# Adaptive-norm transformer block with attention, selective scan and routed feed-forward

A Trainium2 kernel in raw Bass, and a series of changes to it. Each change is traced through the code, then its result is given.

The kernel runs a block of causal attention, a selective scan and a routed low-rank feed-forward layer over 32 batches in raw engine programs. Each engine walks its own list in `ORDER`, in which a sign shifts a step to the previous or next batch, so that several batches overlap. PE fills three shared PSUM banks chosen by `PLACE`, and `Bank.fill` makes it wait until the bank's last contents have been read. The scan has 64 steps a batch: Pool fills a ring of eight `state` slots, ACT makes decays in three banks, DVE scans, DVE or Pool multiplies by C, and PE adds the result. Semaphores with cumulative counts per batch order all of it, the DMA loads that SP issues included.

## The inputs

The reference program's inputs, by name, type and shape:

~~~text
L0_attn_x: float32 [32, 512, 256]
L0_attn_ln1_w: float32 [256]
L0_attn_ln1_b: float32 [256]
L0_attn_ln2_w: float32 [256]
L0_attn_ln2_b: float32 [256]
L0_attn_q_w: float32 [256, 256]
L0_attn_q_b: float32 [256]
L0_attn_k_w: float32 [256, 256]
L0_attn_k_b: float32 [256]
L0_attn_v_w: float32 [256, 256]
L0_attn_v_b: float32 [256]
L0_attn_o_w: float32 [256, 256]
L0_attn_o_b: float32 [256]
L0_attn_in_proj_w: float32 [256, 1024]
L0_attn_conv_w: float32 [512, 4]
L0_attn_conv_b: float32 [512]
L0_attn_x_proj_w: float32 [512, 48]
L0_attn_dt_w: float32 [16, 512]
L0_attn_dt_b: float32 [512]
L0_attn_A_log: float32 [512, 16]
L0_attn_D_param: float32 [512]
L0_attn_ssm_out_w: float32 [512, 256]
L0_attn_mix_weight: float32 [256]
L0_attn_ffn_w1: float32 [256, 1024]
L0_attn_ffn_b1: float32 [1024]
L0_attn_ffn_w2: float32 [1024, 256]
L0_attn_ffn_b2: float32 [256]
L0_ffn_base_w: float32 [256, 256]
L0_ffn_base_b: float32 [256]
L0_ffn_lora_A: float32 [8, 256, 16]
L0_ffn_lora_B: float32 [8, 16, 256]
L0_ffn_router_w: float32 [8, 256]
L0_ffn_router_b: float32 [8]
L0_c: float32 [32, 256]
L0_wmod: float32 [256, 1536]
~~~

## The kernel

This version passes the check below. Parts that the changes do not touch are left out, as marked.

~~~python
from contextlib import ExitStack
import concourse.bass as bass
from concourse import mybir
ALU = mybir.AluOpType
ACT = mybir.ActivationFunctionType
F32 = mybir.dt.float32
BF16 = mybir.dt.bfloat16
AX_X = mybir.AxisListType.X
B, L, D = 32, 512, 256
P = 128
TB = L // P
KT = D // P
H, HD = 16, 16
G = 4
NG = H // G
DI = 2 * D
J = DI // P
N = 16
R = 16
K_CONV = 4
FF = 4 * D
FT = FF // P
E, LR = 8, 16
EPS = 1e-5
LORA_SCALE = 2.0
SOFTPLUS_CAP = 80.0
JP = 2
UNITS = N * J // JP
SCANS = UNITS * JP
PASSES = J // JP
PASS = SCANS // PASSES
BANKS = 3
DECAYS = 3
DECAY_BANK = [e % DECAYS for e in range(SCANS)]
if DECAYS == 3:
    DECAY_BANK[-1] = 1
RING = 8
BC_SLOTS = 4
POOL_C = [e for e in range(SCANS) if e // JP % 4 == 3]
DVE_C = [e for e in range(SCANS) if e not in POOL_C]
Q_PART = [0, 0, 1, 1, 2, 0]
K_PART = [0, 1, 0, 1, 0, 2]
TERMS = len(Q_PART)
QK_LOADS = 7
QK_SET = [0, 1, 2, 1]
QK_ROWS = TERMS * HD
MASKED = -1e30
class Signal:
    def __init__(self, sem, per):
        self.sem, self.per = sem, per
class Batch:
    def __init__(self, reg, off):
        self.reg, self.off = reg, off
    @property
    def index(self):
        return self.off if self.reg is None else self.reg * 2 + self.off
    def next(self, n=1):
        return Batch(self.reg, self.off + n)
    def at(self, signal, n=None):
        n = signal.per if n is None else n
        fixed = self.off * signal.per + n
        return fixed if self.reg is None else self.reg * (2 * signal.per) + fixed
    def wait(self, engine, signal, n=None):
        engine.wait_ge(signal.sem, self.at(signal, n))
    def wait_last(self, engine, signal, n=None):
        n = signal.per if n is None else n
        if self.reg is None and self.off == 0:
            return
        engine.wait_ge(signal.sem, self.next(-1).at(signal, n))
class Bank:
    def __init__(self):
        self.last = None
    def fill(self, pe, b, freed_by, n):
        if self.last is not None:
            before, signal, count = self.last
            before.wait(pe, signal, count)
        self.last = b, freed_by, n
    def into_loop(self, reg):
        b, signal, n = self.last
        self.last = Batch(reg, b.off), signal, n
        self.entry = b.off, signal, n
    def out_of_loop(self, turns):
        b, signal, n = self.last
        assert self.entry == (b.off - 2, signal, n)
        self.last = Batch(None, b.off + turns - 2), signal, n
def adaln_block(nc: bass.Bass, d, out):
    ctx = ExitStack()
    with ctx:
        def sb(name, shape, dt=F32):
            return ctx.enter_context(nc.sbuf_tensor(name, shape, dt))
        def pb(name):
            return ctx.enter_context(nc.psum_tensor(name, [P, 512], F32))
        def sem(name):
            return ctx.enter_context(nc.semaphore(name))
        def sig(name, per):
            return Signal(sem(name), per)
        def dram(name, shape, dt=F32):
            return nc.dram_tensor(name, shape, dt).ap()
# ... lines 99 to 113 left out
        w_la = sb("w_la", [P, KT, E * LR])
        w_lb = sb("w_lb", [P, D])
        w_rt = sb("w_rt", [P, KT, E])
        ident = sb("ident", [P, P])
        identb = sb("identb", [P, P], BF16)
        mask_qk = sb("mask_qk", [P, P], BF16)
        A = sb("A", [P, J, N])
        D_par = sb("D_par", [P, J])
        conv_w = sb("conv_w", [P, J, K_CONV])
        conv_b = sb("conv_b", [P, J])
        dt_b = sb("dt_b", [P, J])
        ln1 = sb("ln1", [P, 2, KT])
        ln2 = sb("ln2", [P, 2, KT])
# ... lines 127 to 149 left out
        def stats_tiles(name):
            return (sb(name + "_st", [P, TB, 6]), sb(name + "_mv", [P, TB, 2]), sb(name + "_rs", [P, TB]))
        lns = [stats_tiles(f"ln{n}") for n in range(4)]
        REGION = 12288
        region = sb("region", [P, REGION])
        at = [0]
        def view(words, dt=F32):
            v = region[:, at[0]:at[0] + words]
            at[0] += words
            assert at[0] <= REGION
            return v if dt == F32 else v.bitcast(dt)
# ... lines 161 to 173 left out
        def gT(b):
            return scan_in[:, b.off % 2].rearrange("p a j t -> p (a j) t")
        def ygT(b):
            return dts[:, b.off % 2]
        def nrm(b):
            return us[:, b.off % 2, 0:2].rearrange("p a (t f) -> p (a t) f", f=D)
        def ax(b):
            return us[:, b.off % 2, 2].rearrange("p (t f) -> p t f", t=TB)
        def axT(b):
            return us[:, b.off % 2, 3]
# ... lines 184 to 236 left out
        pp_ok = sig("pp_ok", len(POOL_C))
        def product_after(e):
            return (pp_ok, POOL_C.index(e) + 1) if e in POOL_C else (p_ok, DVE_C.index(e) + 1)
        def decay_read_after(e):
            return (s_ok, e + 1) if e in POOL_C else product_after(e)
        z_ps, z_raw, z_ok = sig("z_ps", TB), sig("z_raw", TB), sig("z_ok", 1)
        qks_in = [sig(f"qks_in{s}", QK_SET.count(s) * QK_LOADS * 16) for s in range(3)]
        s_ps, mx_ok = sig("s_ps", 12 * NG), sig("mx_ok", 11 * NG)
        nm_ok, mr_ok, mrow_in = sig("nm_ok", NG), sig("mr_ok", 2 * NG), sig("mrow_in", 32 * NG)
        t_ps, p_exp, pv_ok = sig("t_ps", H * TB), sig("p_exp", H * TB), sig("pv_ok", NG * TB)
        o_ev, ot_ps, rd_ok, on_ok = sig("o_ev", NG), sig("ot_ps", NG), sig("rd_ok", NG), sig("on_ok", NG)
        at_ps, at_ok, op_ps, x1p_in, x1p_ok = (sig("at_ps", KT), sig("at_ok", KT), sig("op_ps", 2),
                                               sig("x1p_in", 16), sig("x1p_ok", 2))
        gated = sig("gated", PASSES * TB // 2)
# ... lines 251 to 254 left out
        xr_in, modg_in, modf_in, x2_ok = sig("xr_in", 16), sig("modg_in", 32), sig("modf_in", 16), sig("x2_ok", 2)
        n3, h3_ps, h3_ok = sig("n3", TB), sig("h3_ps", KT), sig("h3_ok", KT)
        rt_ps, rt_c, ex_ok, ew_ok = sig("rt_ps", 1), sig("rt_c", 7), sig("ex_ok", 1), sig("ew_ok", 4)
        la_ps, ax_ok, axt_ps, axt_ok = sig("la_ps", 1), sig("ax_ok", 1), sig("axt_ps", 1), sig("axt_ok", 1)
        out_ps, o_sum, o_gb, o_fin, out_done = (sig("out_ps", 2), sig("o_sum", 2), sig("o_gb", 1),
                                                sig("o_fin", 1), sig("out_done", 16))
        block = ctx.enter_context(nc.Block())
        def last_of_attention(b, eng):
            b.wait(eng, op_ps)
        def drive(eng, order, step, banks=()):
            def turn(b, first, last):
                for name, shift in order:
                    if not (first and shift < 0 or last and shift > 0):
                        step(name, b.next(shift))
# ... lines 269 to 285 left out
        def parity(b):
            return b.off % 2
        @block.sync
        def _(sp):
            n_loads = [0]
            def load(dst, src):
                n_loads[0] += 1
                sp.dma_start(dst, src).then_inc(w_loaded, 16)
            sp.wait_ge(built, CLEARED)
            load(c_raw[0:B, :], d["c"])
            load(w_mod, d["wmod"].rearrange("(k p) n -> p k n", p=P))
# ... lines 297 to 331 left out
            assert n_loads[0] == N_LOADS, n_loads[0]
            sp.wait_ge(dve_c, MODS_DONE)
            sp.dma_start(ones_d.rearrange("o h t -> o (h t)"), ones_b[0:2, :]).then_inc(ones_stored, 16)
            sp.wait_ge(ones_stored, 16)
            sp.dma_start(mod_rows, mods[0:B, :]).then_inc(mod_stored, 16)
            sp.dma_start(mod_cols.rearrange("b p c -> p b c"), mod_t).then_inc(mod_stored, 16)
            sp.wait_ge(mod_stored, 32)
            sp.wait_ge(dve_c, DVE_SETUP)
            for s in range(3):
                sp.dma_start(Ks[s][QK_ROWS:QK_ROWS + 2], ones_d).then_inc(ones_in, 16)
            def bc_row(b, k, row):
                slot = k % BC_SLOTS
                before, last = (b, k - BC_SLOTS) if k >= BC_SLOTS else (b.next(-1), k - BC_SLOTS + UNITS)
                if before.reg is not None or before.off >= 0:
                    e = JP * last + JP - 1
                    if row == 0:
                        before.wait(sp, b_ok, e + 1)
                    else:
                        before.wait(sp, *product_after(e))
                sp.dma_start(bc[:, slot, row], bc_d[b.index, k // N, row * N + k % N].partition_broadcast(P))\
                  .then_inc(bc_in[row][slot], 16)
            def step(name, b):
                if name[:2] in ("rb", "rc"):
                    bc_row(b, int(name[2:]), int(name[1] == "c"))
                elif name == "load":
                    b.wait_last(sp, hres_out)
                    sp.dma_start(xt[:], d["x"][b.index].rearrange("(t p) f -> p t f", p=P)).then_inc(x_in.sem, 16)
                    sp.dma_start(mod_a[:].rearrange("p a f -> p (a f)"),
                                 mod_rows[b.index, 0:2 * D].partition_broadcast(P)).then_inc(moda_in.sem, 16)
                elif name == "l1a":
                    b.wait(sp, h_made)
                    sp.dma_start(hres_d[b.index].rearrange("(t p) f -> p t f", p=P), xt[:]).then_inc(hres_out.sem, 16)
                elif name[:2] == "qk":
                    n = int(name[2])
                    b.wait(sp, qk_s, 4 * n + 4)
                    sp.dma_start(qk_d[b.index, n // 2, :, (n % 2) * P:(n % 2 + 1) * P].rearrange("c p t -> p c t"),
                                 qkp[:]).then_inc(qk_out.sem, 16)
                elif name == "xp":
                    b.wait(sp, xp_ok)
                    sp.dma_start(bc_d[b.index, 0], dbc[R:R + 2 * N, :]).then_inc(bc_out.sem, 16)
                    b.wait_last(sp, t_ps, G * TB)
                    sp.dma_start(bc_d[b.index, 1], dbc[R:R + 2 * N, :]).then_inc(bc_out.sem, 16)
                elif name[:2] == "ld":
                    g = int(name[2])
                    s = QK_SET[g]
                    if g == 0:
                        b.wait(sp, qk_out)
                    elif g == 3:
                        b.wait(sp, t_ps, 2 * G * TB)
                    else:
                        b.wait_last(sp, t_ps, (4 if g == 1 else 3) * G * TB)
                    q_src, k_src = (qk_d[b.index, op, :, g * G * HD:(g + 1) * G * HD]
                                    .rearrange("c (r h) t -> c r (h t)", h=G) for op in range(2))
                    pair = 2 * HD
                    for part in range(2):
                        sp.dma_start(Qs[s][part * pair:(part + 1) * pair],
                                     q_src[part:part + 1].broadcast_to([2, HD, G * L])).then_inc(qks_in[s].sem, 16)
                        sp.dma_start(Ks[s][part * pair:(part + 1) * pair], k_src[0:2]).then_inc(qks_in[s].sem, 16)
                    sp.dma_start(Qs[s][2 * pair:2 * pair + HD], q_src[2]).then_inc(qks_in[s].sem, 16)
                    sp.dma_start(Qs[s][2 * pair + HD:3 * pair], q_src[0]).then_inc(qks_in[s].sem, 16)
                    if g == 0:
                        b.wait(sp, bc_out)
                    sp.dma_start(Ks[s][2 * pair:3 * pair], k_src[0:3:2]).then_inc(qks_in[s].sem, 16)
                elif name[:2] == "mt":
                    g = int(name[2])
                    b.wait(sp, mr_ok, 2 * g + 2)
                    for part in range(2):
                        dst = Qs[QK_SET[g]][QK_ROWS + part:QK_ROWS + part + 1].rearrange("o h (q p) -> o (h q) p", p=P)
                        sp.dma_start(dst, mrow[:, part, :]).then_inc(mrow_in.sem, 16)
                elif name == "x1p":
                    b.wait_last(sp, x2_ok, 1)
                    b.wait(sp, hres_out)
                    sp.dma_start(x1[:], hres_d[b.index].rearrange("(t p) f -> p t f", p=P)).then_inc(x1p_in.sem, 16)
                elif name == "xr":
                    sp.wait_ge(built, CLEARED)
                    b.wait_last(sp, o_fin)
                    last_of_attention(b, sp)
                    sp.dma_start(xr, d["x"][b.index].rearrange("(t p) f -> p t f", p=P)).then_inc(xr_in.sem, 16)
                    for a, col in ((0, 2), (1, 5)):
                        sp.dma_start(mod_g[:, a], mod_rows[b.index, col * D:(col + 1) * D].partition_broadcast(P))\
                          .then_inc(modg_in.sem, 16)
                    sp.dma_start(mod_f[:], mod_cols[b.index]).then_inc(modf_in.sem, 16)
                elif name == "put":
                    b.wait(sp, o_fin)
                    sp.dma_start(out[b.index].rearrange("(t p) f -> p t f", p=P), nrm(b)).then_inc(out_done.sem, 16)
            drive(sp, ORDER["SP"], step)
            sp.wait_ge(out_done.sem, 16 * B)
            sp.wait_ge(hres_out.sem, 16 * B)
            sp.wait_ge(qk_out.sem, 64 * B)
            sp.wait_ge(bc_out.sem, 16 * PASSES * B)
        @block.gpsimd
        def _(pool):
            count = [0]
            def link(ins):
                count[0] += 1
                ins.then_inc(pool_c, 1)
                pool.wait_ge(pool_c, count[0])
            for tile, value in ((c_raw, 0.0), (rt_raw, 0.0), (w_xp[:], 0.0), (w_dt[:], 0.0)):
                nc.gpsimd.memset(tile, value).then_inc(built, 1)
            nc.gpsimd.memset(eps4[:], EPS).then_inc(built, 1)
            nc.gpsimd.memset(mhalf4[:], -0.5).then_inc(built, 1)
            nc.gpsimd.memset(vt[:], 1.0).then_inc(built, 1)
            nc.gpsimd.memset(ones_b, 1.0).then_inc(built, 1)
            link(nc.gpsimd.memset(ident[:], 0.0))
            nc.gpsimd.affine_select(out=ident[:], in_=ident[:], compare_op=ALU.not_equal, fill=1.0,
                                    base=0, pattern=[[-1, P]], channel_multiplier=1).then_inc(built, 1)
            link(nc.gpsimd.memset(mask_f, 0.0))
            nc.gpsimd.affine_select(out=mask_f, in_=mask_f, compare_op=ALU.is_ge, fill=MASKED,
                                    base=0, pattern=[[-1, P]], channel_multiplier=1).then_inc(built, 1)
            def rstd(b, n):
                b.wait(pool, mv[n])
                nc.gpsimd.tensor_tensor(lns[n][2][:], lns[n][1][:, :, 1], eps4[:], ALU.add).then_inc(ve[n].sem, 1)
                b.wait(pool, ve[n])
                nc.gpsimd.tensor_tensor(lns[n][2][:], lns[n][2][:], mhalf4[:], ALU.pow).then_inc(rs[n].sem, 1)
            def row(ap):
                return ap.unsqueeze(1).broadcast_to([P, TB, D])
            def row_in(b, k, row):
                return Signal(bc_in[row][k % BC_SLOTS], 16 * UNITS // BC_SLOTS), 16 * (k // BC_SLOTS + 1)
            def times_c(b, e):
                slot = state[:, e % RING]
                b.wait(pool, s_ok, e + 1)
                b.wait(pool, *row_in(b, e // JP, 1))
                nc.gpsimd.tensor_tensor(slot, slot, bc[:, e // JP % BC_SLOTS, 1, :], ALU.mult).then_inc(pp_ok.sem, 1)
            def fill_state(b, e):
                k = e // JP
                if e == 0:
                    b.wait(pool, u_ok)
                b.wait(pool, *row_in(b, k, 0))
                if e >= RING:
                    b.wait(pool, y_ok, e - RING + 1)
                else:
                    b.wait_last(pool, y_ok, SCANS + e - RING + 1)
                nc.gpsimd.tensor_tensor(state[:, e % RING], us[:, parity(b), k // N * JP + e % JP, :],
                                        bc[:, k % BC_SLOTS, 0, :], ALU.mult).then_inc(b_ok.sem, 1)
            def step(name, b):
                if name[:4] == "fill":
                    fill_state(b, int(name[4:]))
                elif name[:2] == "pc":
                    times_c(b, int(name[2:]))
                elif name == "l0s":
                    rstd(b, 0)
                elif name == "l0a":
                    b.wait(pool, n0)
                    b.wait(pool, moda_in)
                    b.wait_last(pool, xt_ps)
                    nc.gpsimd.tensor_tensor(ht[:], xt[:], row(mod_a[:, 1, :]), ALU.mult).then_inc(h_made.sem, 1)
                elif name == "l0b":
                    b.wait(pool, h_made, 1)
                    nc.gpsimd.tensor_tensor(ht[:], ht[:], row(mod_a[:, 0, :]), ALU.add).then_inc(h_made.sem, 1)
                elif name == "l0c":
                    b.wait(pool, h_made, 2)
                    nc.gpsimd.tensor_tensor(xt[:], ht[:], row(ob_row[:]), ALU.add).then_inc(h_made.sem, 1)
                elif name == "l1s":
                    rstd(b, 1)
                elif name in ("u0", "u1"):
                    par = parity(b)
                    half = slice(int(name[1]) * J // 2, (int(name[1]) + 1) * J // 2)
                    b.wait(pool, dt_ok)
                    nc.gpsimd.tensor_tensor(us[:, par, half], dts[:, par, half], xc[:, half], ALU.mult)\
                      .then_inc(u_ok.sem, 1)
                elif name == "l2s":
                    rstd(b, 2)
                elif name == "f1_0":
                    b.wait(pool, n2)
                    nc.gpsimd.tensor_tensor(x1[:], x1[:], row(f2b_row[:]), ALU.add).then_inc(x1b.sem, 1)
                elif name == "x2":
                    b.wait(pool, r_ok)
                    b.wait(pool, modg_in)
                    b.wait(pool, xr_in)
                    nc.gpsimd.tensor_tensor(nrm(b), x1[:], row(mod_g[:, 0, :]), ALU.mult).then_inc(x2_ok.sem, 1)
                elif name == "x2b":
                    b.wait(pool, x2_ok, 1)
                    nc.gpsimd.tensor_tensor(xr, xr, nrm(b), ALU.add).then_inc(x2_ok.sem, 1)
                elif name == "l3s":
                    rstd(b, 3)
                elif name == "gb":
                    b.wait(pool, o_sum)
                    nc.gpsimd.tensor_tensor(nrm(b), nrm(b), row(mod_g[:, 1, :]), ALU.mult).then_inc(o_gb.sem, 1)
                elif name == "put":
                    b.wait(pool, o_gb)
                    nc.gpsimd.tensor_tensor(nrm(b), nrm(b), xr, ALU.add).then_inc(o_fin.sem, 1)
# ... lines 513 to 515 left out
        def _(act):
# ... lines 517 to 524 left out
            def decay(b, e):
                k = e // JP
                j, n = k // N * JP + e % JP, k % N
                if e == 0:
                    b.wait(act, dt_ok)
                scanned = (DECAY_BANK + DECAY_BANK[:e])[::-1].index(DECAY_BANK[e])
                if scanned < e:
                    b.wait(act, *decay_read_after(e - 1 - scanned))
                else:
                    b.wait_last(act, *decay_read_after(SCANS + e - 1 - scanned))
                act.activation(pD[DECAY_BANK[e]][:], dts[:, parity(b), j], ACT.Exp,
                               scale=A[:, j, n:n + 1]).then_inc(a_ok.sem, 1)
            def step(name, b):
# ... lines 538 to 624 left out
                elif name[:2] == "yt":
                    j = int(name[2])
                    b.wait(act, yt_ps, j + 1)
                    b.wait_last(act, so_ps)
                    act.activation(ygT(b)[:, j], pM[bank_of(name)][:], ACT.Copy).then_inc(yt_ok.sem, 1)
                elif name[:3] == "h2t":
                    k = int(name[3])
# ... lines 632 to 642 left out
                elif name[:3] == "h3t":
# ... lines 644 to 646 left out
                    act.activation(h2T[:, k], pM[bank_of(name)][:], ACT.Identity, scale=mod_f[:, KT + k:KT + k + 1],
                                   bias=mod_f[:, k:k + 1]).then_inc(h3_ok.sem, 1)
                elif name == "route2":
                    b.wait(act, rt_c)
                    act.activation(ew[:], lg[:], ACT.Exp).then_inc(ex_ok.sem, 1)
                elif name == "axt":
                    b.wait(act, axt_ps)
                    act.activation(axT(b), pM[bank_of(name)][:], ACT.Copy).then_inc(axt_ok.sem, 1)
            drive(act, ORDER["ACT"], step)
        @block.tensor
        def _(pe):
            pe.wait_ge(w_loaded, 16 * N_LOADS)
            pe.wait_ge(built, BUILT)
            pe.wait_ge(act_c, 3)
            n_pe = [0]
            def done(ins, read_by):
                n_pe[0] += 1
                ins.then_inc(pe_c, 1)
                pe.wait_ge(dve_c, read_by)
# ... lines 666 to 684 left out
            done(t, MODS_DONE)
            pe.wait_ge(dve_c, DVE_SETUP)
            pe.wait_ge(ones_in, 48)
            banks = [Bank() for _ in range(BANKS)]
            def next_bank(name, b, freed_by, n):
                banks[bank_of(name)].fill(pe, b, freed_by, n)
                return pM[bank_of(name)]
            def y_part(t, jj):
                at_ = t % 2 * JP * P + jj * P
                return pY[t // 2][:, at_:at_ + P]
            def skip_part(b, jp):
                b.wait(pe, xd_ok)
                if jp:
                    b.wait(pe, gated, jp * TB // 2)
                else:
                    b.wait_last(pe, gated)
                for t in range(TB):
                    for jj in range(JP):
                        ins = pe.matmul(y_part(t, jj), xc[:, jp * JP + jj, t * P:(t + 1) * P], ident[:],
                                        is_transpose=True, start=(t % 2 == 0 and jj == 0), stop=False,
                                        skip_group_check=True)
                ins.then_inc(d_done.sem, 1)
            def add(b, e):
                b.wait(pe, *product_after(e))
                for t in range(TB):
                    ins = pe.matmul(y_part(t, e % JP), state[:, e % RING, t * P:(t + 1) * P],
                                    ident[:], is_transpose=True, start=False,
                                    stop=(e % PASS >= PASS - JP), skip_group_check=True)
                ins.then_inc(y_ok.sem, 1)
            def turned(name, src, sig_, b, freed_by, n):
                ps = next_bank(name, b, freed_by, n)
                for t in range(TB):
                    ins = pe.transpose(ps[:, t * P:(t + 1) * P], src(t), ident[:])
                ins.then_inc(sig_.sem, 1)
            def probs_v(b, g, kb):
                if kb == 0:
                    b.wait(pe, v_ok)
                    next_bank(f"pv{g}_0", b, o_ev, g + 1)
                pO = pM[bank_of(f"pv{g}_0")]
                b.wait(pe, p_exp, (g * TB + kb + 1) * G)
                for h in range(G):
                    ins = pe.matmul(pO[32 * h:32 * h + HD + 1, kb * P:L], vt[:, kb, g * G + h, :],
                                    probs[kb % 2][:, h, 0:L - kb * P], start=(kb == 0), stop=(kb == TB - 1),
                                    skip_group_check=True)
                ins.then_inc(pv_ok.sem, 1)
            def step(name, b):
# ... lines 731 to 783 left out
                elif name[:2] == "mx":
                    g, e = int(name[2]), int(name[4:])
                    q, kk = Qs[QK_SET[g]], Ks[QK_SET[g]]
                    if e == 0:
                        b.wait(pe, qks_in[QK_SET[g]], (QK_SET[:g].count(QK_SET[g]) + 1) * QK_LOADS * 16)
                    qb, heads = MAX_FILLS[e]
                    n = (qb + 1) * P
                    ps = next_bank(name, b, mx_ok, 11 * g + e + 1)
                    for s, h in enumerate(heads):
                        pe.matmul(ps[:, s * n:(s + 1) * n], q[0:QK_ROWS, h, qb * P:(qb + 1) * P],
                                  kk[0:QK_ROWS, h, 0:n], start=True, stop=False, skip_group_check=True)
                        ins = pe.matmul(ps[:, (s + 1) * n - P:(s + 1) * n], identb[:], mask_qk[:],
                                        start=False, stop=True, skip_group_check=True)
                    ins.then_inc(s_ps.sem, 1)
                elif name[:2] == "mt":
                    g = int(name[2])
                    b.wait(pe, nm_ok, g + 1)
                    ps = next_bank(name, b, mr_ok, 2 * g + 2)
                    pe.transpose(ps[0:16, 0:P], nmx[:], ident[:]).then_inc(s_ps.sem, 1)
                elif name[:2] == "st":
                    g, kb, h = int(name[2]), int(name[4]), int(name[6])
# ... lines 805 to 811 left out
                    pe.matmul(ps[:, 0:P], mask_qk[:], identb[:], start=False, stop=True,
                              skip_group_check=True).then_inc(t_ps.sem, 1)
                elif name[:2] == "on":
                    g = int(name[2])
                    b.wait(pe, o_ev, g + 1)
                    turned(name, lambda t: oT[:, t * P:(t + 1) * P], ot_ps, b, on_ok, g + 1)
                elif name[:2] == "ot":
# ... lines 819 to 821 left out
                elif name[:2] == "op":
                    n = int(name[2])
                    b.wait(pe, at_ok)
                    ps = next_bank(name, b, x1p_ok, n + 1)
                    for t in range(2):
# ... lines 827 to 868 left out
                elif name == "route":
                    b.wait(pe, h3_ok)
                    ps = next_bank(name, b, rt_c, 1)
                    for t in range(TB):
# ... lines 873 to 899 left out
        def _(dve):
            count = [0]
            def link(ins):
                count[0] += 1
                ins.then_inc(dve_c, 1)
                dve.wait_ge(dve_c, count[0])
            v = nc.vector
            dve.wait_ge(built, BUILT)
            dve.wait_ge(w_loaded, 16 * N_LOADS)
            dve.wait_ge(pe_c, 1)
# ... lines 910 to 933 left out
            link(v.tensor_copy(identb[:], ident[:]))
            for n in range(2):
                for k in range(KT):
                    link(v.tensor_copy(w_qkv[:, n, k].rearrange("p (g r h) -> p g r h", g=NG, h=G),
                                       qk_raw[:, n, k].rearrange("p (g h r) -> p g r h", g=NG, h=G)))
            link(v.tensor_copy(mask_qk[:], mask_f))
            dve.wait_ge(act_c, 1)
            link(v.tensor_scalar(nalpha, alpha, -1.0, 1.0, ALU.mult, ALU.add))
            link(v.tensor_tensor(w_o[:], w_o[:], alpha.unsqueeze(1).broadcast_to([P, KT, D]), ALU.mult))
            link(v.tensor_tensor(ob_row[:], ob_row[:], alpha, ALU.mult))
            link(v.tensor_tensor(w_ssm[:], w_ssm[:], nalpha.unsqueeze(1).broadcast_to([P, J, D]), ALU.mult))
            for bank in pM:
                link(v.memset(bank[:], 0.0))
            assert count[0] == DVE_SETUP, count[0]
            def stats(b, n, src):
                st, mvt, _ = lns[n]
                for t in range(TB):
                    v.bn_stats(st[:, t, :], src[:, t, :]).then_inc(bn[n].sem, 1)
                b.wait(dve, bn[n])
                v.memset(held[:], 0.0)
                for t in range(TB):
                    v.bn_aggr(mvt[:, t, :], st[:, t, :]).then_inc(mv[n].sem, 1)
            def normalise(b, n, dst, src, sig_):
                _, mvt, rst = lns[n]
                b.wait(dve, rs[n])
                for t in range(TB):
                    v.tensor_scalar(dst[:, t, :], src[:, t, :], mvt[:, t, 0:1], rst[:, t:t + 1],
                                    ALU.subtract, ALU.mult).then_inc(sig_.sem, 1)
            def scan(b, e):
                b.wait(dve, b_ok, e + 1)
                b.wait(dve, a_ok, e + 1)
                decay, h = pD[DECAY_BANK[e]][:], state[:, e % RING]
                v.tensor_tensor_scan(h if e in POOL_C else decay, decay, h, 0.0, ALU.mult, ALU.add)\
                 .then_inc(s_ok.sem, 1)
            def times_c(b, e):
                slot = e // JP % BC_SLOTS
                b.wait(dve, s_ok, e + 1)
                b.wait(dve, Signal(bc_in[1][slot], 16 * UNITS // BC_SLOTS), 16 * (e // JP // BC_SLOTS + 1))
                v.tensor_tensor(state[:, e % RING], pD[DECAY_BANK[e]][:], bc[:, slot, 1, :], ALU.mult)\
                 .then_inc(p_ok.sem, 1)
            def step(name, b):
# ... lines 975 to 983 left out
                elif name == "l1s":
                    b.wait(dve, h_made, 2)
                    stats(b, 1, ht)
                elif name == "l1a":
                    b.wait(dve, h_made)
                    normalise(b, 1, ht, ht, n1)
                elif name[:2] == "qk":
# ... lines 991 to 1003 left out
                elif name in ("xs0", "xs1", "xs2", "xs3"):
                    j = int(name[2])
                    b.wait(dve, xs_a, j + 1)
                    for s in range(1, K_CONV):
                        if s > 1:
                            b.wait(dve, xs_c, 3 * j + s - 1)
                        v.scalar_tensor_tensor(
                            out=xc[:, j, s:L], in0=pM[bank_of(name)][:, 0:L - s],
                            scalar=conv_w[:, j, K_CONV - 1 - s:K_CONV - s], in1=xc[:, j, s:L],
                            op0=ALU.mult, op1=ALU.add).then_inc(xs_c.sem, 1)
                elif name == "sp1":
                    par = parity(b)
                    b.wait(dve, dt_x)
                    v.tensor_scalar(dts[:, par], us[:, par], SOFTPLUS_CAP, None, ALU.min).then_inc(dt_m.sem, 1)
                elif name == "sp3":
                    par = parity(b)
                    b.wait(dve, dt_e)
                    v.tensor_tensor(dts[:, par], dts[:, par], us[:, par], ALU.max).then_inc(dt_ok.sem, 1)
                elif name == "ud":
                    b.wait(dve, u_ok)
                    for j in range(J):
                        v.tensor_scalar(xc[:, j], xc[:, j], D_par[:, j:j + 1], None, ALU.mult).then_inc(xd_ok.sem, 1)
                elif name[:2] == "mx":
                    g, e = int(name[2]), int(name[4:])
                    if e == 0 and g:
                        b.wait(dve, nm_ok, g)
                    qb, heads = MAX_FILLS[e]
                    n = (qb + 1) * P
                    b.wait(dve, s_ps, 12 * g + e + 1)
                    v.tensor_reduce(mx[:, g % 2].rearrange("p (h q) -> p h q", q=TB)[:, heads[0]:heads[-1] + 1, qb],
                                    pM[bank_of(name)][:, 0:len(heads) * n].rearrange("p (h k) -> p h k", k=n),
                                    AX_X, ALU.max).then_inc(mx_ok.sem, 1)
                    if e == len(MAX_FILLS) - 1:
                        b.wait(dve, mx_ok, 11 * (g + 1))
                        if g:
                            b.wait(dve, s_ps, 12 * g)
                        else:
                            b.wait_last(dve, s_ps)
                        v.tensor_scalar(nmx[:], mx[:, g % 2], -1.0, None, ALU.mult).then_inc(nm_ok.sem, 1)
                elif name[:2] == "mt":
                    g = int(name[2])
                    b.wait(dve, s_ps, 12 * g + 12)
                    if g:
                        b.wait(dve, mrow_in, 32 * g)
# ... lines 1048 to 1072 left out
                elif name in ("gate0", "gate1"):
                    jp = int(name[4])
                    b.wait(dve, y_ok, (jp + 1) * PASS)
                    b.wait(dve, z_ok)
                    for n in range(TB // 2):
# ... lines 1078 to 1105 left out
                elif name == "route":
# ... lines 1107 to 1112 left out
                    for t in range(TB):
                        v.max(top[:, t, :], lg[:, t, :]).then_inc(rt_c.sem, 1)
                    b.wait(dve, rt_c, 5)
                    v.tensor_tensor(keep[:], lg[:], top[:, :, 1:2].broadcast_to([P, TB, E]), ALU.is_ge)\
# ... lines 1117 to 1120 left out
                elif name == "lora":
                    b.wait(dve, ex_ok)
                    v.tensor_tensor(ew[:], ew[:], keep[:], ALU.mult).then_inc(ew_ok.sem, 1)
                    b.wait(dve, ew_ok, 1)
                    v.tensor_reduce(esum[:], ew[:], AX_X, ALU.add).then_inc(ew_ok.sem, 1)
                    b.wait(dve, ew_ok, 2)
                    v.reciprocal(esum[:], esum[:]).then_inc(ew_ok.sem, 1)
# ... lines 1128 to 1144 left out
MAX_FILLS = ([(3, [h]) for h in range(G)] + [(2, [h]) for h in range(G)]
             + [(1, [0, 1]), (1, [2, 3]), (0, [0, 1, 2, 3])])
N_LOADS = 41
CLEARED = 4
BUILT = 10
MODS_READY = 16
MODS_DONE = MODS_READY + 1
DVE_SETUP = MODS_DONE + 10 + BANKS
def parse(text):
    return [(name.lstrip("+-"), {"-": -1, "+": 1}.get(name[0], 0)) for name in text.split()]
ORDER = {engine: parse(text) for engine, text in {
    "SP": """
        -rb20 -rc19 -rc21 -rc20 -rb21 -rb22 -rb23 -mt2 -ld3 -rb25 -rc22 -rc25 -rb26 -rb24 -rc23 -rb27 -rc26 -rc24
        -rb28 -rc28 -rb29 xp -rc27 -rb30 -rc30 -rb31 -mt3 -rc29 ld0 rb0 -rc31 rb1 rb2 rc0 rc1 rc2 ld1 rb3 rb4 rc3
# ... lines 1159 to 1211 left out
        mx3_10 c50 +sp1 mt3 scan52 c51 c52 scan53 c53 scan54 scan55 scan56 scan57 c56 scan58 c57 c58 +sp3 scan59
        scan60 c59 scan61 c60 scan62 c61 scan63 +ud +scan0 on2
    """,
}.items()}
PLACE = {}
PLACE.update((name, 0) for name in """
    xt1 qk2 xs0 xs3 dt2 v0 v1 z0 z1 z2 mx0_0 z3 st0_0_2 st0_0_3 st0_1_0 mx1_3 st0_3_0 st0_3_3 mx1_5 mx1_6
    mx1_8 mt1 st1_0_1 mx2_1 st1_1_1 st1_1_3 st1_2_0 st1_2_1 mx2_8 mx2_9 st1_2_2 st1_3_1 mt2 st1_3_2 st1_3_3
    on1 mx3_2 mx3_3 mx3_4 mx3_6 mx3_8 st2_1_1 mx3_10 mt3 st2_2_3 st2_3_1 st2_3_2 on2 st3_0_1 st3_0_2 st3_1_0
    st3_1_2 st3_2_0 st3_2_2 st3_3_3 op1 f1_0 f1_3 f1_7 f2_0 h3t0 route lora axt out0
""".split())
PLACE.update((name, 1) for name in """
    qk0 qk3 xs1 xs2 xp mx0_1 mx0_2 mx0_4 mx0_5 mx0_7 mt0 mx1_1 st0_1_3 st0_2_0 st0_2_1 st0_2_2 st0_2_3
    st0_3_1 st0_3_2 mx1_4 mx1_7 mx1_9 st1_0_0 mx2_0 mx2_2 mx2_5 st1_1_0 st1_1_2 mx2_6 mx2_7 st1_2_3 mx2_10
    st1_3_0 st2_0_0 mx3_0 mx3_1 mx3_5 mx3_7 st2_1_0 st2_1_3 st2_2_0 st2_2_1 st2_2_2 st2_3_0 st2_3_3 st3_0_0
    st3_1_3 st3_2_1 st3_2_3 st3_3_0 st3_3_1 st3_3_2 on3 ot0 op0 yt3 sso0 h2t1 f1_1 f1_2 f1_5 f2_1 h3t1 out1
""".split())
PLACE.update((name, 2) for name in """
    xt0 qk1 dt0 dt1 dt3 mx0_3 mx0_6 mx0_8 mx0_9 mx0_10 st0_0_0 st0_0_1 mx1_0 st0_1_1 mx1_2 st0_1_2 pv0_0
    mx1_10 on0 st1_0_2 st1_0_3 mx2_3 mx2_4 pv1_0 st2_0_1 st2_0_2 st2_0_3 mx3_9 st2_1_2 pv2_0 st3_0_3 st3_1_1
    pv3_0 ot1 yt0 yt1 yt2 sso1 h2t0 f1_4 f1_6
""".split())
def bank_of(name):
    return PLACE[name]
_INS = ["x", "ln1_w", "ln1_b", "ln2_w", "ln2_b", "q_w", "q_b", "k_w", "k_b", "v_w", "v_b", "o_w", "o_b",
        "in_proj_w", "conv_w", "conv_b", "x_proj_w", "dt_w", "dt_b", "A_log", "D_param", "ssm_out_w",
        "mix_weight", "ffn_w1", "ffn_b1", "ffn_w2", "ffn_b2"]
_INS = {**{n: "L0_attn_" + n for n in _INS},
        **{n: "L0_ffn_" + n for n in ("base_w", "base_b", "lora_A", "lora_B", "router_w", "router_b")},
        "c": "L0_c", "wmod": "L0_wmod"}
def kernel(**inputs):
# ... lines 1243 to 1248 left out
    for name, full in _INS.items():
        a = _np.ascontiguousarray(inputs[full])
        arrays[f"in_{name}_dram"] = a
        args[name] = nc.dram_tensor(f"in_{name}_dram", a.shape, _mybir.dt.from_np(a.dtype), kind="ExternalInput").ap()
    out = nc.dram_tensor("out_dram", (B, L, D), _mybir.dt.float32, kind="ExternalOutput").ap()
# ... lines 1254 to 1257 left out
~~~

## The check

Each version is built for the chip and then run in the instruction-level simulator with its race detector on. The run must end, and the outputs must be finite and agree with the reference within bounds. A version can fail by a data race (a PSUM bank conflict among them), a semaphore race, a deadlock, NaN or inf, wrong values, a read of memory that it has not written, or a refusal by the build. The simulator fills memory that was never written with NaN and refuses most reads of bytes that still belong to an earlier tile.

## Change 1, to the kernel above

~~~diff
--- before.py
+++ after.py
@@ -376,10 +376,10 @@
                     s = QK_SET[g]
                     if g == 0:
                         b.wait(sp, qk_out)
-                    elif g == 3:
+                    if g == 3:
                         b.wait(sp, t_ps, 2 * G * TB)
                     else:
-                        b.wait_last(sp, t_ps, (4 if g == 1 else 3) * G * TB)
+                        b.wait_last(sp, t_ps, (4 if g == 1 else g + 1) * G * TB)
                     q_src, k_src = (qk_d[b.index, op, :, g * G * HD:(g + 1) * G * HD]
                                     .rearrange("c (r h) t -> c r (h t)", h=G) for op in range(2))
                     pair = 2 * HD
~~~

The change makes the load of group 0 wait for `qk_out` and also for the previous batch's `t_ps` at `G * TB`, leaving the other groups' counts as they were. Two things are to be checked: whether `t_ps` at `G * TB` covers every read of `Qs[0]` and `Ks[0]` by the previous batch, and whether SP can meet that wait at `ld0`'s place in `ORDER`.

`QK_SET = [0, 1, 2, 1]` gives set 0 to group 0 alone. Its readers in a batch are the eleven `mx0_` fills and the sixteen `st0_` steps. Each `st` step adds 1 to `t_ps`, 64 a batch, and `probs_v` counts the matching `p_exp` in group order with `(g * TB + kb + 1) * G`, so 16 closes group 0. The Trainium skill's TensorE page states that matmuls finish in program order. The `mx0_` reads are closed by `-mt3`, which stands before `ld0`: SP waits there for `mr_ok` 8, and DVE's `mt3` waits first for `s_ps` 48, the count of all 44 `mx` and four `mt` fills. Every read of set 0 is over.

SP's list has `-mt2 -ld3`, then `xp`, then `-mt3 -rc29 ld0`. `-ld3` has waited for the previous batch's `t_ps` at 32 and `xp` for 16. Counts only rise, so the new wait is met when SP reaches it. For batch 0 `wait_last` returns at once. `ld1` keeps 64, `ld2` keeps 48 and `ld3` its own branch.

Verdict: it passes the check.

Result: the version passed the check.

## Change 2, on top of change 1

This one passes the check and is taken as given; a later change starts from it.

~~~diff
--- before.py
+++ after.py
@@ -368,9 +368,8 @@
                                  qkp[:]).then_inc(qk_out.sem, 16)
                 elif name == "xp":
                     b.wait(sp, xp_ok)
-                    sp.dma_start(bc_d[b.index, 0], dbc[R:R + 2 * N, :]).then_inc(bc_out.sem, 16)
-                    b.wait_last(sp, t_ps, G * TB)
-                    sp.dma_start(bc_d[b.index, 1], dbc[R:R + 2 * N, :]).then_inc(bc_out.sem, 16)
+                    for jp in range(PASSES):
+                        sp.dma_start(bc_d[b.index, jp], dbc[R:R + 2 * N, :]).then_inc(bc_out.sem, 16)
                 elif name[:2] == "ld":
                     g = int(name[2])
                     s = QK_SET[g]
@@ -1215,21 +1214,21 @@
 }.items()}
 PLACE = {}
 PLACE.update((name, 0) for name in """
-    xt1 qk2 xs0 xs3 dt2 v0 v1 z0 z1 z2 mx0_0 z3 st0_0_2 st0_0_3 st0_1_0 mx1_3 st0_3_0 st0_3_3 mx1_5 mx1_6
-    mx1_8 mt1 st1_0_1 mx2_1 st1_1_1 st1_1_3 st1_2_0 st1_2_1 mx2_8 mx2_9 st1_2_2 st1_3_1 mt2 st1_3_2 st1_3_3
-    on1 mx3_2 mx3_3 mx3_4 mx3_6 mx3_8 st2_1_1 mx3_10 mt3 st2_2_3 st2_3_1 st2_3_2 on2 st3_0_1 st3_0_2 st3_1_0
-    st3_1_2 st3_2_0 st3_2_2 st3_3_3 op1 f1_0 f1_3 f1_7 f2_0 h3t0 route lora axt out0
+    on3 ot0 op1 yt2 sso1 z2 mx0_2 h2t1 z3 mx0_6 f1_3 mx0_9 f1_6 xt0 mt0 st0_0_0 st0_0_2 mx1_0 qk1 st0_1_1
+    h3t1 mx1_3 route st0_1_3 st0_2_1 xs0 lora st0_2_3 out0 st0_3_0 st0_3_2 mx1_4 mx1_6 mx1_8 mx1_10 on0
+    st1_0_1 st1_0_3 mx2_1 mx2_3 mx2_5 st1_1_1 st1_1_3 mx2_7 st1_2_1 mx2_9 st1_2_3 st1_3_0 mt2 st1_3_3 xs3
+    st2_0_0 mx3_0 st2_0_2 mx3_2 xp mx3_5 mx3_7 mx3_9 dt1 dt3 st2_1_1 st2_1_2 st2_2_0 mt3 st2_2_3 st2_3_1
+    st2_3_3 st3_0_0 st3_0_2 st3_1_0 st3_1_2 st3_2_0 st3_2_2 st3_3_0 st3_3_2
 """.split())
 PLACE.update((name, 1) for name in """
-    qk0 qk3 xs1 xs2 xp mx0_1 mx0_2 mx0_4 mx0_5 mx0_7 mt0 mx1_1 st0_1_3 st0_2_0 st0_2_1 st0_2_2 st0_2_3
-    st0_3_1 st0_3_2 mx1_4 mx1_7 mx1_9 st1_0_0 mx2_0 mx2_2 mx2_5 st1_1_0 st1_1_2 mx2_6 mx2_7 st1_2_3 mx2_10
-    st1_3_0 st2_0_0 mx3_0 mx3_1 mx3_5 mx3_7 st2_1_0 st2_1_3 st2_2_0 st2_2_1 st2_2_2 st2_3_0 st2_3_3 st3_0_0
-    st3_1_3 st3_2_1 st3_2_3 st3_3_0 st3_3_1 st3_3_2 on3 ot0 op0 yt3 sso0 h2t1 f1_1 f1_2 f1_5 f2_1 h3t1 out1
+    v0 ot1 yt0 yt3 z0 mx0_0 mx0_3 f1_0 mx0_4 mx0_7 f1_4 f1_5 f1_7 f2_1 qk0 st0_0_1 st0_0_3 mx1_1 st0_1_0 h3t0
+    mx1_2 qk2 st0_1_2 st0_2_0 qk3 xs1 st0_2_2 axt out1 st0_3_1 st0_3_3 mx1_5 mx1_7 mx1_9 mt1 st1_0_0 st1_0_2
+    mx2_0 mx2_2 mx2_4 st1_1_0 st1_1_2 mx2_6 st1_2_0 mx2_8 st1_2_2 mx2_10 st1_3_1 st1_3_2 xs2 on1 st2_0_1
+    mx3_1 st2_0_3 mx3_3 mx3_4 mx3_6 mx3_8 dt0 dt2 st2_1_0 mx3_10 st2_1_3 st2_2_1 st2_2_2 st2_3_0 st2_3_2 on2
+    st3_0_1 st3_0_3 st3_1_1 st3_1_3 st3_2_1 st3_2_3 st3_3_1 st3_3_3
 """.split())
 PLACE.update((name, 2) for name in """
-    xt0 qk1 dt0 dt1 dt3 mx0_3 mx0_6 mx0_8 mx0_9 mx0_10 st0_0_0 st0_0_1 mx1_0 st0_1_1 mx1_2 st0_1_2 pv0_0
-    mx1_10 on0 st1_0_2 st1_0_3 mx2_3 mx2_4 pv1_0 st2_0_1 st2_0_2 st2_0_3 mx3_9 st2_1_2 pv2_0 st3_0_3 st3_1_1
-    pv3_0 ot1 yt0 yt1 yt2 sso1 h2t0 f1_4 f1_6
+    v1 op0 yt1 sso0 z1 mx0_1 h2t0 f1_1 mx0_5 f1_2 mx0_8 mx0_10 f2_0 xt1 pv0_0 pv1_0 pv2_0 pv3_0
 """.split())
 def bank_of(name):
     return PLACE[name]
~~~

## Change 3, to the kernel above

~~~diff
--- before.py
+++ after.py
@@ -45,6 +45,7 @@
 QK_SET = [0, 1, 2, 1]
 QK_ROWS = TERMS * HD
 MASKED = -1e30
+LOWEST = -3e38
 class Signal:
     def __init__(self, sem, per):
         self.sem, self.per = sem, per
@@ -117,6 +118,7 @@
         ident = sb("ident", [P, P])
         identb = sb("identb", [P, P], BF16)
         mask_qk = sb("mask_qk", [P, P], BF16)
+        causal = sb("causal", [P, L])
         A = sb("A", [P, J, N])
         D_par = sb("D_par", [P, J])
         conv_w = sb("conv_w", [P, J, K_CONV])
@@ -241,7 +243,7 @@
             return (s_ok, e + 1) if e in POOL_C else product_after(e)
         z_ps, z_raw, z_ok = sig("z_ps", TB), sig("z_raw", TB), sig("z_ok", 1)
         qks_in = [sig(f"qks_in{s}", QK_SET.count(s) * QK_LOADS * 16) for s in range(3)]
-        s_ps, mx_ok = sig("s_ps", 12 * NG), sig("mx_ok", 11 * NG)
+        s_ps, mx_ok = sig("s_ps", 12 * NG), sig("mx_ok", G * TB * NG)
         nm_ok, mr_ok, mrow_in = sig("nm_ok", NG), sig("mr_ok", 2 * NG), sig("mrow_in", 32 * NG)
         t_ps, p_exp, pv_ok = sig("t_ps", H * TB), sig("p_exp", H * TB), sig("pv_ok", NG * TB)
         o_ev, ot_ps, rd_ok, on_ok = sig("o_ev", NG), sig("ot_ps", NG), sig("rd_ok", NG), sig("on_ok", NG)
@@ -258,6 +260,8 @@
         la_ps, ax_ok, axt_ps, axt_ok = sig("la_ps", 1), sig("ax_ok", 1), sig("axt_ps", 1), sig("axt_ok", 1)
         out_ps, o_sum, o_gb, o_fin, out_done = (sig("out_ps", 2), sig("o_sum", 2), sig("o_gb", 1),
                                                 sig("o_fin", 1), sig("out_done", 16))
+        def maxima_after(g, e):
+            return g * G * TB + sum(len(heads) for _, heads in MAX_FILLS[:e + 1])
         block = ctx.enter_context(nc.Block())
         def last_of_attention(b, eng):
             b.wait(eng, op_ps)
@@ -788,12 +792,10 @@
                         b.wait(pe, qks_in[QK_SET[g]], (QK_SET[:g].count(QK_SET[g]) + 1) * QK_LOADS * 16)
                     qb, heads = MAX_FILLS[e]
                     n = (qb + 1) * P
-                    ps = next_bank(name, b, mx_ok, 11 * g + e + 1)
+                    ps = next_bank(name, b, mx_ok, maxima_after(g, e))
                     for s, h in enumerate(heads):
-                        pe.matmul(ps[:, s * n:(s + 1) * n], q[0:QK_ROWS, h, qb * P:(qb + 1) * P],
-                                  kk[0:QK_ROWS, h, 0:n], start=True, stop=False, skip_group_check=True)
-                        ins = pe.matmul(ps[:, (s + 1) * n - P:(s + 1) * n], identb[:], mask_qk[:],
-                                        start=False, stop=True, skip_group_check=True)
+                        ins = pe.matmul(ps[:, s * n:(s + 1) * n], q[0:QK_ROWS, h, qb * P:(qb + 1) * P],
+                                        kk[0:QK_ROWS, h, 0:n], start=True, stop=True, skip_group_check=True)
                     ins.then_inc(s_ps.sem, 1)
                 elif name[:2] == "mt":
                     g = int(name[2])
@@ -937,6 +939,8 @@
                     link(v.tensor_copy(w_qkv[:, n, k].rearrange("p (g r h) -> p g r h", g=NG, h=G),
                                        qk_raw[:, n, k].rearrange("p (g h r) -> p g r h", g=NG, h=G)))
             link(v.tensor_copy(mask_qk[:], mask_f))
+            link(v.memset(causal[:, 0:L - P], 0.0))
+            link(v.tensor_copy(causal[:, L - P:L], mask_f))
             dve.wait_ge(act_c, 1)
             link(v.tensor_scalar(nalpha, alpha, -1.0, 1.0, ALU.mult, ALU.add))
             link(v.tensor_tensor(w_o[:], w_o[:], alpha.unsqueeze(1).broadcast_to([P, KT, D]), ALU.mult))
@@ -1030,11 +1034,15 @@
                     qb, heads = MAX_FILLS[e]
                     n = (qb + 1) * P
                     b.wait(dve, s_ps, 12 * g + e + 1)
-                    v.tensor_reduce(mx[:, g % 2].rearrange("p (h q) -> p h q", q=TB)[:, heads[0]:heads[-1] + 1, qb],
-                                    pM[bank_of(name)][:, 0:len(heads) * n].rearrange("p (h k) -> p h k", k=n),
-                                    AX_X, ALU.max).then_inc(mx_ok.sem, 1)
+                    v.memset(held[:], 0.0)
+                    for s, h in enumerate(heads):
+                        scores = pM[bank_of(name)][:, s * n:(s + 1) * n]
+                        v.tensor_tensor_reduce(out=scores, in0=scores, in1=causal[:, L - n:L], scale=1.0,
+                                               scalar=LOWEST, op0=ALU.add, op1=ALU.max,
+                                               accum_out=mx[:, g % 2, h * TB + qb:h * TB + qb + 1])\
+                         .then_inc(mx_ok.sem, 1)
                     if e == len(MAX_FILLS) - 1:
-                        b.wait(dve, mx_ok, 11 * (g + 1))
+                        b.wait(dve, mx_ok, maxima_after(g, e))
                         if g:
                             b.wait(dve, s_ps, 12 * g)
                         else:
@@ -1149,7 +1157,7 @@
 BUILT = 10
 MODS_READY = 16
 MODS_DONE = MODS_READY + 1
-DVE_SETUP = MODS_DONE + 10 + BANKS
+DVE_SETUP = MODS_DONE + 12 + BANKS
 def parse(text):
     return [(name.lstrip("+-"), {"-": -1, "+": 1}.get(name[0], 0)) for name in text.split()]
 ORDER = {engine: parse(text) for engine, text in {
~~~

The change moves the causal mask of the row maxima from a PE matmul to a DVE `tensor_tensor_reduce` against a new `causal` tile, and counts `mx_ok` per head. Two things are to be checked: whether each `accum_out` column of `mx` receives the maximum over exactly the permitted columns of its head, and whether every wait on `mx_ok` names the count reached after the reductions it needs.

`scores` holds `n = (qb + 1) * P` columns of one head, and `causal[:, L - n:L]` pairs them with `n - P` zeros and then `mask_f`, which is 0 up to the diagonal and -1e30 beyond. The maximum starts from `LOWEST` and lands in column `h * TB + qb`, the old layout. Each column is right. The fills hold eight times 1, then 2, 2 and 4 heads, so `maxima_after` gives 1 to 8, 10, 12 and 16 in group 0, and 64 closes a batch. Those counts are right too.

What decides is `v.memset(held[:], 0.0)`. `held` is one tile, and this memset raises no semaphore. `mx0_0` writes it, then `mx0_1` writes it again after waiting for `s_ps` 2. PE raises that count from bank 1, while `mx0_0` sits in bank 0, so `fill` does not wait there for `mx_ok` 1. `s_ps` 2 thus proves nothing about the first memset.

Two writes of `held` stand unordered, which is a data race. Both store 0.0, so in either order the tile holds the same bytes, but the simulator's rule is broken.

Verdict: it fails with a data race.

Result: the version failed with a data race.

~~~text
RaceCondition: Single-core race (core 0)
WRITE(held) without proper synchronization with prior op WRITE(held) which is DVE instruction #113, but this WRITE is only synchronized with DVE instructions through #111.
Prior Instruction I-14779 : DVE Memset wait:S[s_ps]>=1 out=[dt.float32@held_set:[[1, 128], [1, 1]]] mode=Const constant=0 
Current Instruction I-14782 : DVE Memset wait:S[s_ps]>=2 out=[dt.float32@held_set:[[1, 128], [1, 1]]] mode=Const constant=0 
~~~

## Change 4, on top of change 1

~~~diff
--- before.py
+++ after.py
@@ -355,6 +355,7 @@
                     bc_row(b, int(name[2:]), int(name[1] == "c"))
                 elif name == "load":
                     b.wait_last(sp, hres_out)
+                    b.wait_last(sp, h_made)
                     sp.dma_start(xt[:], d["x"][b.index].rearrange("(t p) f -> p t f", p=P)).then_inc(x_in.sem, 16)
                     sp.dma_start(mod_a[:].rearrange("p a f -> p (a f)"),
                                  mod_rows[b.index, 0:2 * D].partition_broadcast(P)).then_inc(moda_in.sem, 16)
@@ -389,8 +390,6 @@
                         sp.dma_start(Ks[s][part * pair:(part + 1) * pair], k_src[0:2]).then_inc(qks_in[s].sem, 16)
                     sp.dma_start(Qs[s][2 * pair:2 * pair + HD], q_src[2]).then_inc(qks_in[s].sem, 16)
                     sp.dma_start(Qs[s][2 * pair + HD:3 * pair], q_src[0]).then_inc(qks_in[s].sem, 16)
-                    if g == 0:
-                        b.wait(sp, bc_out)
                     sp.dma_start(Ks[s][2 * pair:3 * pair], k_src[0:3:2]).then_inc(qks_in[s].sem, 16)
                 elif name[:2] == "mt":
                     g = int(name[2])
~~~

The change adds a wait on the previous batch's `h_made` before `load` and removes the wait on `bc_out` from `ld0`. Two things are to be checked: whether every read of `bc_d` by `bc_row` comes after a wait that proves the stores of `xp` have landed, and whether the `h_made` count awaited by `load` can be reached at that place in SP's order.

`xp` stores 32 rows of `dbc` into `bc_d[b.index, 0]`, then into `bc_d[b.index, 1]`, and each store adds 16 to `bc_out`. `bc_row` reads one of those rows with a DMA of its own. Its waits name `b_ok` and `product_after`, which concern the slot's earlier unit; for `rb0` of the first batch `before.off` is -1, so it waits on nothing. SP's list has `xp` and later `ld0 rb0`, and the wait on `bc_out` inside `ld0` was what stood between them.

The Trainium skill's DMA page states that two DMAs on one queue are not ordered: the later may read while the earlier write is still pending, and only the full completion count proves that it landed. `rb0` therefore reads `bc_d` while the first store to it is unproven. This is a data race, and a chip could load stale B values.

The wait in `load` is harmless. `hres_out` rises only from the store in SP's `l1a`, issued after SP waited there for `h_made` of that batch, so the count is already reached.

Verdict: it fails with a data race.

Result: the version failed with a data race.

~~~text
RaceCondition: Single-core race (core 0)
READ(bc_d) without proper synchronization with prior op WRITE(bc_d) that updates bc_out to 16, but this READ only waited on bc_out >= 0. Both are SDMA packets (numbered per (queue, engine) ring, over the whole run, in the order their producers registered them): prior is packets on HWDGE queue of SP (qSPDynamicHW) engines 0,1,2,3,4,5,6,7,8,9,10,11,12,13,14,15 (#54 on engine 0); current is packets on HWDGE queue of SP (qSPDynamicHW) engines 0,1,2,3,4,5,6,7,8,9,10,11,12,13,14,15 (#63 on engine 0): the two DMAs spray these bytes over their engines differently (or the simulator does not know which  [cut]
[cut]
~~~

## Change 5, on top of change 2

~~~diff
--- before.py
+++ after.py
@@ -36,7 +36,7 @@
     DECAY_BANK[-1] = 1
 RING = 8
 BC_SLOTS = 4
-POOL_C = [e for e in range(SCANS) if e // JP % 4 == 3]
+POOL_C = [e for e in range(SCANS) if e % 8 == 7]
 DVE_C = [e for e in range(SCANS) if e not in POOL_C]
 Q_PART = [0, 0, 1, 1, 2, 0]
 K_PART = [0, 1, 0, 1, 0, 2]
@@ -342,12 +342,14 @@
             def bc_row(b, k, row):
                 slot = k % BC_SLOTS
                 before, last = (b, k - BC_SLOTS) if k >= BC_SLOTS else (b.next(-1), k - BC_SLOTS + UNITS)
+                if k % N == 0:
+                    b.wait(sp, bc_out)
                 if before.reg is not None or before.off >= 0:
-                    e = JP * last + JP - 1
-                    if row == 0:
-                        before.wait(sp, b_ok, e + 1)
-                    else:
-                        before.wait(sp, *product_after(e))
+                    for e in range(JP * last, JP * last + JP):
+                        if row == 0:
+                            before.wait(sp, b_ok, e + 1)
+                        else:
+                            before.wait(sp, *product_after(e))
                 sp.dma_start(bc[:, slot, row], bc_d[b.index, k // N, row * N + k % N].partition_broadcast(P))\
                   .then_inc(bc_in[row][slot], 16)
             def step(name, b):
@@ -355,6 +357,7 @@
                     bc_row(b, int(name[2:]), int(name[1] == "c"))
                 elif name == "load":
                     b.wait_last(sp, hres_out)
+                    b.wait_last(sp, h_made)
                     sp.dma_start(xt[:], d["x"][b.index].rearrange("(t p) f -> p t f", p=P)).then_inc(x_in.sem, 16)
                     sp.dma_start(mod_a[:].rearrange("p a f -> p (a f)"),
                                  mod_rows[b.index, 0:2 * D].partition_broadcast(P)).then_inc(moda_in.sem, 16)
@@ -388,8 +391,6 @@
                         sp.dma_start(Ks[s][part * pair:(part + 1) * pair], k_src[0:2]).then_inc(qks_in[s].sem, 16)
                     sp.dma_start(Qs[s][2 * pair:2 * pair + HD], q_src[2]).then_inc(qks_in[s].sem, 16)
                     sp.dma_start(Qs[s][2 * pair + HD:3 * pair], q_src[0]).then_inc(qks_in[s].sem, 16)
-                    if g == 0:
-                        b.wait(sp, bc_out)
                     sp.dma_start(Ks[s][2 * pair:3 * pair], k_src[0:3:2]).then_inc(qks_in[s].sem, 16)
                 elif name[:2] == "mt":
                     g = int(name[2])
@@ -402,9 +403,10 @@
                     b.wait(sp, hres_out)
                     sp.dma_start(x1[:], hres_d[b.index].rearrange("(t p) f -> p t f", p=P)).then_inc(x1p_in.sem, 16)
                 elif name == "xr":
-                    sp.wait_ge(built, CLEARED)
+                    last_of_attention(b, sp)
+                    b.wait(sp, at_ok)
                     b.wait_last(sp, o_fin)
-                    last_of_attention(b, sp)
+                    b.wait_last(sp, h3_ok)
                     sp.dma_start(xr, d["x"][b.index].rearrange("(t p) f -> p t f", p=P)).then_inc(xr_in.sem, 16)
                     for a, col in ((0, 2), (1, 5)):
                         sp.dma_start(mod_g[:, a], mod_rows[b.index, col * D:(col + 1) * D].partition_broadcast(P))\
~~~

The change leaves Pool every eighth C product, makes `bc_row` wait for both products of a unit, moves the `bc_out` wait from `ld0` to `bc_row`, and alters the waits of `load` and `xr`. Two things are to be checked: whether `ORDER` runs each `times_c` on the engine that `POOL_C` and `DVE_C` name, and whether `bc_row` waits for all readers of a `bc` slot.

`POOL_C` now holds 7, 15, up to 63, and `DVE_C` the other 56 scans, but `ORDER` is untouched. It was laid out for a `POOL_C` with 6 and 7 in it, and its printed DVE stretch reads `c53 scan54 scan55 scan56 scan57 c56`, without a `c54`. The shortage starts at scan 6: `product_after(6)` is now `p_ok` 7, while `c0` to `c5` raise six. `decay9` reuses the bank of scan 6, so it waits for `p_ok` 7, and `scan9` waits for its `a_ok` 10.

The printed stretch closes the circle. `scan57` waits for `a_ok` 58 from `decay57`. That reuses the bank of scan 54 and waits for `p_ok` 49. `c53` left the count at 42, and `c56` and its successors stand behind `scan57`. ACT and DVE wait for each other: a deadlock.

`bc_row` names both scans of a unit, yet for unit 3 the second is `pp_ok` 1, which product 6 on Pool already raises. That second fault would release the slot before product 7, but `rc7` has to pass `p_ok` 7 first.

Verdict: it deadlocks.

Result: the version deadlocked.

~~~text
DeadlockException: Deadlock detected!
simulate(): machine quiescent with 27 timeline(s) still parked — deadlock:
  core 0 I-15981: parked on SemWait { wait: SyncWait { sync_type: semaphore, id: 162, ant_name: Some("a_ok"), wait_mode: sem_ge_imm, wait_value: Some(10), wait_reg: None }, receive_overhead_ns: 7 }
  core 0 I-15983: parked on DeviceAcquire { device: Engine { engine: DVE, component: WAIT_STAGE }, role: OTHER, parts: DeviceParts { mask: 65535, mode: 0 } }
  core 0 I-173: parked on SemWait { wait: SyncWait { sync_type: semaphore, id: 163, ant_name: Some("b_ok"), wait_mode: sem_ge_imm, wait_value: Some(13), wait_reg: None }, receive_overhead_ns: 0 }
[cut]
~~~

## Change 6, to the kernel above

~~~diff
--- before.py
+++ after.py
@@ -342,12 +342,14 @@
             def bc_row(b, k, row):
                 slot = k % BC_SLOTS
                 before, last = (b, k - BC_SLOTS) if k >= BC_SLOTS else (b.next(-1), k - BC_SLOTS + UNITS)
+                if k % N == 0:
+                    b.wait(sp, bc_out)
                 if before.reg is not None or before.off >= 0:
-                    e = JP * last + JP - 1
-                    if row == 0:
-                        before.wait(sp, b_ok, e + 1)
-                    else:
-                        before.wait(sp, *product_after(e))
+                    for e in range(JP * last, JP * last + JP):
+                        if row == 0:
+                            before.wait(sp, b_ok, e + 1)
+                        else:
+                            before.wait(sp, *product_after(e))
                 sp.dma_start(bc[:, slot, row], bc_d[b.index, k // N, row * N + k % N].partition_broadcast(P))\
                   .then_inc(bc_in[row][slot], 16)
             def step(name, b):
~~~

The change makes `bc_row` wait on `bc_out` at the first unit of each pass, and on both scans of the slot's earlier unit instead of the last alone. Two things are to be checked: whether `xp` of the same batch precedes each `bc_out` wait in SP's order, and whether each awaited `b_ok`, `p_ok` or `pp_ok` count can be reached without the row that SP is about to load.

`k % N == 0` holds for units 0 and 16. SP's list has `xp`, and later `ld0 rb0`, all of the same batch; `ld0` itself waits for the full `bc_out`, so at `rb0` and the later `rc0` the count is already there. Unit 16 shares slot 0 with units 0, 4, 8 and 12. `rb16` waits for `b_ok` of unit 12, whose fills need the row that `rb12` loaded, and so back to `rb0`; `rc16` goes back to `rc0` through the C products. Both follow `ld0`, and counts only rise, so each new `bc_out` wait is met at once.

For row 0 the loop waits for `b_ok` at `2 * last + 1` and then `2 * last + 2`. The second is the old wait, and it contains the first. For row 1, `e // JP % 4 == 3` gives whole units to Pool, so both scans of a unit count on one semaphore in succession: unit 27 on `pp_ok` 13 and 14, unit 28 on `p_ok` 43 and 44. The larger count is again the old wait, which concerns an earlier unit's row and not the one being loaded.

Verdict: it passes the check.

Result: the version passed the check.
